# A change to a kernel

A Trainium2 kernel in raw Bass. Each change is traced through the code before it is run; then its result is given, and at the end why.

## The inputs

From the reference program:

~~~python
kernel_name = 'mk_conv_preact_d2_conv_nchw96_7a4a91'
~~~

The reference program's inputs, by name, type and shape:

~~~text
x: float32 [2, 96, 256, 256]
L0_conv_norm1_w: float32 [96]
L0_conv_norm1_b: float32 [96]
L0_conv_wq: float32 [96, 64]
L0_conv_wk: float32 [96, 64]
L0_conv_wv: float32 [96, 96]
L0_conv_wproj: float32 [96, 96]
L0_conv_norm2_w: float32 [96]
L0_conv_norm2_b: float32 [96]
L0_conv_fc1_w: float32 [96, 192]
L0_conv_fc1_b: float32 [192]
L0_conv_dw_w: float32 [192, 1, 5, 5]
L0_conv_dw_b: float32 [192]
L0_conv_fc2_w: float32 [192, 96]
L0_conv_fc2_b: float32 [96]
L1_conv_f_w: float32 [96, 96]
L1_conv_f_b: float32 [96]
L1_conv_v_w: float32 [96, 96]
L1_conv_v_b: float32 [96]
L1_conv_proj_w: float32 [96, 96]
L1_conv_proj_b: float32 [96]
L1_conv_sim_alpha: float32 [1]
L1_conv_sim_beta: float32 [1]
~~~

## The kernel

This version passes the check below. Parts that the changes do not touch are left out, as marked.

~~~python
from contextlib import ExitStack
import numpy as np
import concourse.bass as bass
from concourse import mybir
F32 = mybir.dt.float32
BF16 = mybir.dt.bfloat16
ALU = mybir.AluOpType
ACT = mybir.ActivationFunctionType
AX = mybir.AxisListType
B, C, H, W = 2, 96, 256, 256
PS, STEP = 16, 14
NWIN = 19
LAST = H - PS
HEADS, DQ, DV = 4, 16, 24
TOK = PS * PS
GROUP = 3
MLP = 192
PIX = H * W
# ... lines 19 to 21 left out
        @block.gpsimd
        def _(pool):
            for s in semaphores:
                pool.sem_inc(s, BASE)
def constants():
    eye = np.eye(128, dtype=np.float32)
    centre = np.eye(C, dtype=np.float32) - np.float32(1.0 / C)
# ... lines 29 to 36 stand in the diff
    line[2, 2:] = 0.5
# ... lines 38 to 44 stand in the diff
        xin = ctx.enter_context(nc.sbuf_tensor("gn_xin", [C, 2, CH], F32))
        stats = ctx.enter_context(nc.sbuf_tensor("gn_stats", [C, B * PIX // FM, 6], F32))
        loaded = [ctx.enter_context(nc.semaphore(f"gn_loaded{i}")) for i in range(2)]
        read = ctx.enter_context(nc.semaphore("gn_read"))
        aggregated = ctx.enter_context(nc.semaphore("gn_aggregated"))
        block = ctx.enter_context(nc.Block())
        rows = H // PART
        steps = B * PART
        def part(m):
            b, q = m // PART, m % PART
            return x[bass.ds(b, 1), :, bass.ds(q * rows, rows), :].rearrange("a c r w -> (a c) (r w)")
        @block.sync
        def _(sp):
            for i in range(2):
                sp.dma_start(xin[:, i, :], part(i)).then_inc(loaded[i], 16)
            with sp.Fori(0, steps // 2 - 1) as s:
                for i in range(2):
                    sp.wait_ge(read, 2 * s + i + 1)
                    sp.dma_start(xin[:, i, :], part(2 * s + (i + 2))).then_inc(loaded[i], 16)
        @block.vector
        def _(dve):
            per = CH // FM
            with dve.Fori(0, steps // 2) as s:
                for i in range(2):
                    dve.wait_ge(loaded[i], 16 * s + 16)
# ... lines 70 to 73 left out
            for b in range(B):
                n = PIX // FM
                dve.bn_aggr(t["mean_var"][:, b, :], stats[:, b * n:(b + 1) * n, :]).then_inc(aggregated, 1)
            dve.wait_ge(aggregated, B)
def attention_setup(nc, p, t):
    with ExitStack() as ctx:
        def sb(name, shape, dt=F32):
            return ctx.enter_context(nc.sbuf_tensor("as_" + name, shape, dt))
        m2 = sb("m2", [C, 2, B])
        avg = sb("avg", [C, 2, B])
        sq = sb("sq", [C, B])
# ... lines 85 to 91 stand in the diff
        loaded = ctx.enter_context(nc.semaphore("as_loaded"))
        dch = ctx.enter_context(nc.semaphore("as_vector_done"))
        pch = ctx.enter_context(nc.semaphore("as_products_done"))
# ... lines 95 to 125 stand in the diff
            act.activation(sd[:], sq[:], ACT.Sqrt, bias=eps[:]).then_inc(ach, 1)
        @block.tensor
        def _(pe):
# ... lines 129 to 136 stand in the diff
            pe.wait_ge(dch, 9)
            pe.matmul(ps[0:C, 3, 0:B], t["centre"][:], t["gn_shift"][:], start=True, stop=True).then_inc(pch, 1)
        @block.vector
        def _(dve):
            n = [0]
            def link(ins):
                n[0] += 1
                ins.then_inc(dch, 1)
                dve.wait_ge(dch, n[0])
            mv = t["mean_var"]
            dve.wait_ge(loaded, 16 * nload)
            link(dve.tensor_tensor(m2[:, 1, :], mv[:, :, 0], mv[:, :, 0], ALU.mult))
            dve.tensor_copy(m2[:, 0, :], mv[:, :, 0])
            link(dve.tensor_tensor(m2[:, 1, :], m2[:, 1, :], mv[:, :, 1], ALU.add))
            dve.wait_ge(pch, 1)
            dve.tensor_copy(avg[:].rearrange("p a b -> p (a b)"), ps[0:C, 0, 0:2 * B]).then_inc(dch, 1)
            n[0] += 1
            dve.wait_ge(dch, n[0])
            dve.tensor_tensor(sq[:], avg[:, 0, :], avg[:, 0, :], ALU.mult).then_inc(ach, 1)
# ... lines 156 to 164 stand in the diff
            dve.wait_ge(pch, 3)
            link(dve.tensor_copy(t["cen_shift"][:], ps[0:C, 3, 0:B]))
# ... lines 167 to 174 stand in the diff
    CK = 512
    NTOK = 16 * W
    NCK = NTOK // CK
    NT = NTOK // 128
    with ExitStack() as ctx:
        sems = []
        def sb(name, shape, dt=F32):
            return ctx.enter_context(nc.sbuf_tensor("ln_" + name, shape, dt))
        def sem(name):
            sems.append(ctx.enter_context(nc.semaphore("ln_" + name)))
            return sems[-1]
        xin = sb("xin", [C, 2, NTOK])
        z = sb("z", [C, 2, NTOK])
        sq = sb("sq", [C, 2, CK])
        sd = sb("sd", [128, NT])
        rs = sb("rs", [128, NT])
        psum = ctx.enter_context(nc.psum_tensor("ln_ps", [128, 8, 512], F32))
        x_loaded = [ctx.enter_context(nc.semaphore(f"ln_x_loaded{i}")) for i in range(2)]
        stored = [[ctx.enter_context(nc.semaphore(f"ln_stored{i}_{half}")) for half in range(2)] for i in range(2)]
        cen_done, cs_done, sq_done, var_done, sd_done, rs_done, bc_done, z_done = (
            sem(s) for s in ("cen_done", "cs_done", "sq_done", "var_done", "sd_done", "rs_done", "bc_done", "z_done"))
        start_semaphores(nc, sems)
        block = ctx.enter_context(nc.Block())
        def rows_of(a, b, r):
            return a[b, :, bass.ds(r * 16, 16), :].rearrange("c r w -> c (r w)")
# ... lines 200 to 209 left out
        def _(sp):
            def step(u, b, r, k, stats, products):
                if stats:
                    sp.wait_ge(cen_done, BASE + (k - 1) * NCK)
                    sp.dma_start(xin[:, u, :], rows_of(x, b, r)).then_inc(x_loaded[u], 16)
            steps(sp, step)
        @block.gpsimd
        def _(pool):
            def step(u, b, r, k, stats, products):
                if stats:
                    for half in range(2):
                        pool.wait_ge(z_done, BASE + k * NCK + (half + 1) * (NCK // 2))
                        pool.dma_start(ydr[b, :, bass.ds(r * 16 + half * 8, 8), :].rearrange("c r w -> c (r w)"),
                                       z[:, u, half * (NTOK // 2):(half + 1) * (NTOK // 2)]).then_inc(stored[u][half], 16)
            steps(pool, step)
            for i in range(2):
                for half in range(2):
                    pool.wait_ge(stored[i][half], 8 * B * groups)
        @block.tensor
        def _(pe):
            def step(u, b, r, k, stats, products):
                base, was = k * NCK, (k - 1) * NCK
                def variance(c):
# ... lines 233 to 235 left out
                    for s in range(CK // 128):
# ... lines 237 to 239 left out
                if stats:
                    pe.wait_ge(x_loaded[u], 8 * (k - u) + 16)
                for c in range(NCK):
                    if stats:
                        if c >= 3:
                            pe.wait_ge(cs_done, BASE + base + (c - 2))
                        pe.matmul(psum[0:C, c % 3, :], t["cen_w"][:, b, :], xin[:, u, c * CK:(c + 1) * CK], start=True, stop=True).then_inc(cen_done, 1)
                        if c >= 1:
                            variance(c - 1)
                    if products:
# ... lines 250 to 252 left out
                        for s in range(CK // 128):
                            m = pe.matmul(psum[0:C, 4 + c % 4, 128 * s:128 * s + 128],
                                          rs[:, 4 * c + s:4 * c + s + 1].to_broadcast([128, C]), t["eye"][:], start=True, stop=True)
# ... lines 256 to 261 left out
        def _(act):
            def step(u, b, r, k, stats, products):
# ... lines 264 to 266 left out
                for c in range(NCK):
                    if c % (NCK // 2) == 0:
                        act.wait_ge(stored[u][c // (NCK // 2)], 8 * (k - u))
                    act.wait_ge(cen_done, BASE + base + (c + 1))
                    act.activation(z[:, u, c * CK:(c + 1) * CK], psum[0:C, c % 3, :], ACT.Identity, bias=t["cen_shift"][:, b:b + 1]).then_inc(cs_done, 1)
# ... lines 272 to 275 left out
        def _(dve):
            def step(u, b, r, k, stats, products):
                base, was = k * NCK, (k - 1) * NCK
                for c in range(NCK):
                    if stats:
                        dve.wait_ge(cs_done, BASE + base + (c + 1))
                        dve.wait_ge(var_done, BASE + base + (c - 1))
                        zc = z[:, u, c * CK:(c + 1) * CK]
                        dve.tensor_tensor(sq[:, c % 2, :], zc, zc, ALU.mult).then_inc(sq_done, 1)
                    if products:
                        dve.wait_ge(bc_done, BASE + was + (c + 1))
                        zc = z[:, 1 - u, c * CK:(c + 1) * CK]
                        dve.tensor_tensor(zc, psum[0:C, 4 + c % 4, :], zc, ALU.mult).then_inc(z_done, 1)
                if stats:
                    dve.wait_ge(sd_done, BASE + k + 1)
                    dve.wait_ge(bc_done, BASE + base)
                    dve.reciprocal(rs[:], sd[:]).then_inc(rs_done, 1)
            steps(dve, step)
def attention(nc, x, yln, x2, t, batches=B, bands=NWIN):
    VC = 32
# ... lines 296 to 301 stand in the diff
        def sem(name):
            return ctx.enter_context(nc.semaphore("at_" + name))
# ... lines 304 to 310 stand in the diff
        E = sb("E", [128, 2, HEADS, 2 * TOK])
        turned = sb("turned", [128, 2, TOK])
        rden = sb("rden", [128, 2, 8])
        share = sb("share", [128, 2, 8])
        on = sb("on", [128, 2, TOK])
# ... lines 316 to 326 stand in the diff
        max_done, qaug_done, turned_done, rden_done, ot_done = (
# ... lines 328 to 341 stand in the diff
            r = n % NWIN
            return range(0, 8) if r == 0 else range(1, 8) if r < NWIN - 1 else range(7, 8)
        def pieces(n):
            return sum(len(fresh(i)) for i in range(n + 1))
        def carries(n):
            return n + 1 - (n // NWIN + 1)
# ... lines 348 to 353 stand in the diff
                if n:
                    sp.wait_ge(y_turned, YP * n)
                sp.dma_start(rows_in[:], rows_of(yln, n, 0, PS)).then_inc(y_loaded, 16)
# ... lines 357 to 387 stand in the diff
                    if n >= 2:
                        pool.wait_ge(v_done, NWIN * (n - 1))
# ... lines 390 to 395 stand in the diff
                pool.wait_ge(rden_done, m + 1)
                pool.tensor_tensor(share[:, s, :], rden[:, s, :], t["share"][:, 4 * kind(n % NWIN) + kind(w), :], ALU.mult).then_inc(share_done, 1)
                if m >= 2:
                    pool.wait_ge(ot_done, m - 1)
                pool.wait_ge(share_done, m + 1)
                pool.tensor_tensor(on[:, s, :].rearrange("p (a d) -> p a d", d=VC), turned[:, s, :].rearrange("p (a d) -> p a d", d=VC),
                                   share[:, s, :].unsqueeze(2).to_broadcast([128, 8, VC]), ALU.mult).then_inc(on_done, 1)
            def add(m):
                n, w = where(m)
                pool.wait_ge(pr_out, m + 1)
                if w == 0:
                    pool.wait_ge(scaled, pieces(n))
                    if carries(n):
                        pool.wait_ge(carried, carries(n))
                if m:
# ... lines 411 to 420 stand in the diff
                    pool.tensor_copy(acc[:, (n + 1) % 2, 0:(PS - first) * W], acc[:, n % 2, first * W:]).then_inc(carried, 1)
            for piece in range(YP):
# ... lines 423 to 500 stand in the diff
                pe.wait_ge(exp_done, 2 * m + 2)
                pe.wait_ge(v_out, m + 1)
                if m:
                    pe.wait_ge(turned_done, m)
                for z in range(2):
                    for h in range(HEADS):
                        i = pe.matmul(pv_ps[32 * h:32 * h + VC, 0:TOK], vaug[:, m % 2, z, h, :], E[:, m % 2, h, z * TOK:(z + 1) * TOK],
                                      start=(z == 0), stop=(z == 1))
# ... lines 509 to 548 stand in the diff
        def _(dve):
            def maxima(m, p):
                dve.wait_ge(s1_done, 2 * m + p + 1)
                dve.tensor_reduce(mz[:, m % 2].rearrange("p j (h c) -> p h j c", c=32)[:, 2 * p:2 * p + 2, :, DQ],
                                  psum[:, 0:2, :].rearrange("p h (j n) -> p h j n", n=TOK), AX.X, ALU.max).then_inc(max_done, 1)
            def turn(m):
                dve.wait_ge(pv_done, m + 1)
# ... lines 556 to 561 stand in the diff
                dve.wait_ge(on_done, m + 1)
                if m >= 2:
# ... lines 564 to 588 stand in the diff
              "out_shift": ([C, B], F32), "cen_w": ([C, B, C], F32)}
    return {k: ctx.enter_context(nc.sbuf_tensor("t_" + k, s, d)) for k, (s, d) in shapes.items()}
CHK = 512
FG = 16
BLK = 32
OWN = 28
# ... lines 595 to 598 left out
UR = OWN // 2
def conv_constants():
    taps = np.zeros((128, TAPS, 128), np.float32)
# ... lines 602 to 608 left out
def fc1(nc, p, x2, ydr, groups=B * H // FG):
    NTOK = FG * W
    NCK = NTOK // CHK
    NT = NTOK // 128
    with ExitStack() as ctx:
        def sb(name, shape, dt=F32):
            return ctx.enter_context(nc.sbuf_tensor("f1_" + name, shape, dt))
        def sem(name):
            return ctx.enter_context(nc.semaphore("f1_" + name))
# ... lines 618 to 621 left out
        eye = sb("eye", [128, 128])
        centre = sb("centre", [C, C])
# ... lines 624 to 631 left out
        psum = ctx.enter_context(nc.psum_tensor("f1_ps", [128, 8, 512], F32))
        w_loaded, filled, w_set, b_done = sem("w_loaded"), sem("filled"), sem("w_set"), sem("b_done")
        x_loaded = [sem(f"x_loaded{i}") for i in range(2)]
        stored = [sem(f"stored{i}") for i in range(4)]
        cen_done, cs_done, sq_done, var_done, sd_done, rs_done, bc_done, z_done, f_done, y_done = (
            sem(s) for s in ("cen_done", "cs_done", "sq_done", "var_done", "sd_done", "rs_done", "bc_done", "z_done", "f_done", "y_done"))
# ... lines 638 to 646 left out
        def rows_of(a, k):
            return a[bass.ds(k // per, 1), :, bass.ds((k % per) * FG, FG), :].rearrange("a c r w -> (a c) (r w)")
        @block.gpsimd
        def _(pool):
            pool.memset(ones[:], 1.0 / C).then_inc(filled, 1)
            pool.memset(eps[:], 1e-5).then_inc(filled, 1)
            with pool.Fori(0, groups) as k:
                for c in range(NCK):
                    pool.wait_ge(y_done, k * NCK + (c + 1))
                    dst = ydr[:, bass.ds((k % per) * FG + 2 * c, 2), bass.ds(k // per, 1), :]
                    for h in range(2):
                        pool.dma_start(dst[h * C:(h + 1) * C].rearrange("c r b w -> c r (b w)"),
                                       yo[:, c % 4, h, :].rearrange("c (r w) -> c r w", w=W)).then_inc(stored[c % 4], 16)
            for i in range(4):
                pool.wait_ge(stored[i], 64 * groups)
        @block.sync
        def _(sp):
# ... lines 664 to 668 left out
            sp.dma_start(eye[:], p["k_eye"]).then_inc(w_loaded, 16)
            sp.dma_start(centre[:], p["k_centre"]).then_inc(w_loaded, 16)
            for i in range(2):
                sp.dma_start(xin[:, i, :], rows_of(x2, i)).then_inc(x_loaded[i], 16)
            with sp.Fori(0, groups // 2 - 1) as j:
                for u in range(2):
                    k = 2 * j + u
                    sp.wait_ge(cen_done, k * NCK + NCK)
                    sp.dma_start(xin[:, u, :], rows_of(x2, 2 * j + (u + 2))).then_inc(x_loaded[u], 16)
        @block.tensor
        def _(pe):
            pe.wait_ge(w_loaded, 16 * 7)
            pe.wait_ge(filled, 2)
# ... lines 682 to 685 left out
            def step(u, k, stats, products):
# ... lines 687 to 701 left out
                if stats:
                    pe.wait_ge(x_loaded[u], 8 * (k - u) + 16)
                for c in range(NCK):
                    if stats:
                        if c >= 2 or products:
                            pe.wait_ge(cs_done, base + (c - 1))
                        pe.matmul(psum[0:C, c % 2, :], centre[:], xin[:, u, c * CHK:(c + 1) * CHK], start=True, stop=True).then_inc(cen_done, 1)
                        if c >= 1:
                            variance(c - 1)
                    if products:
# ... lines 712 to 716 left out
                        for s in range(CHK // 128):
                            m = pe.matmul(psum[0:C, 3, 128 * s:128 * s + 128], rs[:, 4 * c + s:4 * c + s + 1].to_broadcast([128, C]), eye[:],
# ... lines 719 to 730 left out
        def _(act):
            def step(u, k, stats, products):
                base, was = k * NCK, (k - 1) * NCK
                def gelu(c):
                    act.wait_ge(f_done, was + (c + 1))
                    act.wait_ge(stored[c % 4], 64 * (k - 1) + 32 * (c // 4))
# ... lines 737 to 739 left out
                for c in range(NCK):
                    if stats:
                        act.wait_ge(cen_done, base + (c + 1))
                        act.activation(z[:, u, c * CHK:(c + 1) * CHK], psum[0:C, c % 2, :], ACT.Copy).then_inc(cs_done, 1)
# ... lines 744 to 750 left out
            act.wait_ge(filled, 2)
            steps(act, step)
        @block.vector
        def _(dve):
            dve.wait_ge(b_done, 1)
            dve.wait_ge(w_loaded, 16 * 7)
            dve.tensor_tensor(bias[:], psum[0:C, 3, 0:2], b1[:], ALU.add).then_inc(w_set, 1)
            dve.tensor_scalar(w1[:], w1[:], n2[:, 0:1], None, ALU.mult).then_inc(w_set, 1)
            def step(u, k, stats, products):
                base, was = k * NCK, (k - 1) * NCK
                for c in range(NCK):
                    if stats:
# ... lines 763 to 766 left out
                        dve.tensor_tensor(sq[:, c % 2, :], zc, zc, ALU.mult).then_inc(sq_done, 1)
                    if products:
                        dve.wait_ge(bc_done, was + (c + 1))
                        zc = z[:, 1 - u, c * CHK:(c + 1) * CHK]
                        dve.tensor_tensor(zc, psum[0:C, 3, :], zc, ALU.mult).then_inc(z_done, 1)
# ... lines 772 to 777 left out
def conv(nc, p, ydr, sdr, pairs=NGRP // 2):
    with ExitStack() as ctx:
        def sb(name, shape, dt=F32):
            return ctx.enter_context(nc.sbuf_tensor("cv_" + name, shape, dt))
        def sem(name):
            return ctx.enter_context(nc.semaphore("cv_" + name))
        NS = 3
# ... lines 785 to 791 left out
        yin = sb("yin", [128, NS, B, W + 2 * PAD])
        gl = sb("gl", [128, NS, B * W])
        so = sb("so", [128, NS, B * W])
        psum = ctx.enter_context(nc.psum_tensor("cv_ps", [128, NS, 512], F32))
        w_loaded, filled, chain = sem("w_loaded"), sem("filled"), sem("chain")
        loaded = [sem(f"loaded{i}") for i in range(NS)]
        stored = [sem(f"stored{i}") for i in range(NS)]
        conv_done, gl_done = sem("conv_done"), sem("gl_done")
        summed = sem("summed")
# ... lines 801 to 810 left out
        def _(sp):
            sp.dma_start(taps[:], p["k_taps"]).then_inc(w_loaded, 16)
            sp.wait_ge(filled, 2)
            for c in range(CPB):
                rows = slice(c * BLK, (c + 1) * BLK)
                sp.dma_start(wd[rows, 0:NGRP, :], p["dw_w"].rearrange("(g c) a u v -> c a g (u v)", c=CPB)[c].to_broadcast([BLK, NGRP, TAPS * TAPS])
# ... lines 817 to 883 left out
def fc2(nc, p, x, x2, sdr, x1, tab, edges, batches=B, blocks=NBLK):
    rows = 2 if edges else UR
# ... lines 886 to 888 left out
    with ExitStack() as ctx:
        def sb(nm, shape, dt=F32):
            return ctx.enter_context(nc.sbuf_tensor(name + nm, shape, dt))
        def sem(nm):
            return ctx.enter_context(nc.semaphore(name + nm))
        NB = 1 if edges else 2
# ... lines 895 to 899 left out
        psum = ctx.enter_context(nc.psum_tensor(name + "ps", [128, n_ck, 512], F32))
        w_loaded = sem("w_loaded")
        loaded = [sem(f"loaded{i}") for i in range(NB)]
        stored = [sem(f"stored{i}") for i in range(NB)]
# ... lines 904 to 906 left out
        count = 1 if edges else batches * blocks * 2
# ... lines 908 to 918 left out
        def _(sp):
            sp.dma_start(w2[:], p["fc2_w"].rearrange("(h c) o -> c h o", h=2)).then_inc(w_loaded, 16)
            sp.dma_start(b2[:], p["fc2_b"].rearrange("(c a) -> c a", a=1)).then_inc(w_loaded, 16)
            def unit(n, u, b, t):
                if edges:
                    for i, (b, e) in enumerate(side):
                        at = slice(i * CHK, (i + 1) * CHK)
# ... lines 926 to 980 left out
        def _(act):
            def unit(n, u, b, t):
                act.wait_ge(x1_done, n * n_ck + 2 * n_ck)
                if edges:
                    for i, (b, e) in enumerate(side):
                        at = slice(i * CHK, (i + 1) * CHK)
# ... lines 987 to 1006 left out
EM = CH_HEADS * NCTR
REG = H // 2
NREG = B * 4
NFC = 2 * C + EM
# ... lines 1011 to 1016 left out
def cluster_tables(nc, ctx):
    shapes = {"rhs": [C + 1, NREG, NFC], "value_centres": [EM, NREG, C], "eye": [128, 128], "proj": [C, C], "proj_b": [C, 1],
              "beta": [128, 1], "own_channels": [EM, C]}
    return {k: ctx.enter_context(nc.sbuf_tensor("c_" + k, s, F32)) for k, s in shapes.items()}
def cluster_setup(nc, p, tab, t):
    with ExitStack() as ctx:
        def sb(name, shape, dt=F32):
            return ctx.enter_context(nc.sbuf_tensor("cs_" + name, shape, dt))
# ... lines 1025 to 1031 left out
        scale = sb("scale", [C + 1, B])
        shift = sb("shift", [C, B])
        group = sb("group", [C, C])
# ... lines 1035 to 1048 left out
        psum = ctx.enter_context(nc.psum_tensor("cs_ps", [128, 8, 512], F32))
        loaded = ctx.enter_context(nc.semaphore("cs_loaded"))
# ... lines 1051 to 1106 left out
        def _(dve):
            n = [0]
            def link(ins):
                n[0] += 1
                ins.then_inc(dch, 1)
                dve.wait_ge(dch, n[0])
            def staged():
                dve.sem_inc(stage, 1)
            rows = H // 4
# ... lines 1116 to 1164 left out
def cluster(nc, x1, out, t, halves=B * 2):
# ... lines 1166 to 1174 left out
    with ExitStack() as ctx:
        def sb(name, shape, dt=F32):
            return ctx.enter_context(nc.sbuf_tensor("cl_" + name, shape, dt))
        def sem(name):
            return ctx.enter_context(nc.semaphore("cl_" + name))
# ... lines 1180 to 1198 left out
        psum = ctx.enter_context(nc.psum_tensor("cl_ps", [128, 8, 512], F32))
        loaded = [sem(f"loaded{i}") for i in range(2)]
        stored = [sem(f"stored{i}") for i in range(2)]
        filled, aggs = sem("filled"), sem("aggs")
# ... lines 1203 to 1212 left out
        def rows(a, f, v):
# ... lines 1214 to 1313 left out
        def _(dve):
# ... lines 1315 to 1321 left out
            with dve.Fori(0, halves) as f:
# ... lines 1323 to 1337 left out
                    def link(ins):
                        done[1] += 1
                        ins.then_inc(chain, 1)
                        dve.wait_ge(chain, done[0] + done[1])
# ... lines 1342 to 1382 left out
                with dve.Fori(0, UNITS // 2) as j:
                    for u in range(2):
                        wait_x(dve, f, 1, j, u)
                        dve.wait_ge(stored[u], f * (8 * UNITS) + j * 16)
                        for half in range(2):
                            dve.wait_ge(y_done, f * HP + j * 4 + (2 * u + half + 1))
                            at = slice(512 * half, 512 * half + 512)
# ... lines 1390 to 1406 left out
def program(nc, p, out):
    x = p["x"]
    yln = nc.dram_tensor("y_attention", (B, C, H, W), F32).ap()
    x2 = nc.dram_tensor("x2", (B, C, H, W), F32).ap()
# ... lines 1411 to 1421 left out
    with ExitStack() as ctx:
        tab = {"row_sums": ctx.enter_context(nc.sbuf_tensor("row_sums", [C, B * H, 4], F32)),
               "squares": ctx.enter_context(nc.sbuf_tensor("squares", [C, B, 2 * NBLK + 2], F32))}
# ... lines 1425 to 1450 left out
~~~

## The check

Each version is built for the chip and then run in the instruction-level simulator with its race detector on. The run must end, and the outputs must be finite and agree with the reference within bounds. A version can fail by a data race, a semaphore race, a deadlock, NaN or inf, wrong values, a read of memory that it has not written, or a refusal by the build. The simulator fills memory that was never written with NaN and refuses most reads of bytes that still belong to an earlier tile. The race detector takes semaphore waits and drains, with what follows from them, as order. Queue order serves between TensorE's matmuls and transposes, except in the row-tile case below; on another engine it does not order a compute instruction's write after an earlier compute instruction's read, whatever the distance. It also counts as data races, when nothing orders them, two engines on one PSUM bank and 32-partition quadrant, reads included; two matmuls from different row tiles of one tiling mode into one bank and quadrant; and two Pool instructions in which different Q7 cores both read or both write the same 16 partitions, the cores being counted from each operand's start partition. A wait on an engine's compute instruction covers its earlier compute instructions. Most reads of SBUF or PSUM bytes last written under another tensor's name are refused, padding included.

## Change 1, to the kernel above

~~~diff
--- before.py
+++ after.py
@@ -29,8 +29,8 @@
     group = np.zeros((C, C), np.float32)
     for g in range(C // GROUP):
         group[g * GROUP:(g + 1) * GROUP, g * GROUP:(g + 1) * GROUP] = 1.0 / GROUP
-    one_row = np.zeros((1, 128), np.float32)
-    one_row[0, DQ::32] = 1.0
+    one_rows = np.zeros((128, 1), np.float32)
+    one_rows[DQ::32] = 1.0
     line = np.ones((4, PS), np.float32)
     line[1:, 0:2] = 0.5
     line[0:2, STEP:] = 0.5
@@ -38,7 +38,7 @@
     line[3, 0:STEP] = 0.5
     share = (line[:, None, None, :] * line[None, :, :, None]).reshape(16, 8, 32)
     share = np.tile(share.transpose(2, 0, 1), (HEADS, 1, 1))
-    return {"k_eye": eye, "k_centre": centre, "k_group": group, "k_one_row": one_row, "k_share": share}
+    return {"k_eye": eye, "k_centre": centre, "k_group": group, "k_one_rows": one_rows, "k_share": share}
 def group_norm_statistics(nc, x, t):
     CH, PART, FM = 8192, 8, 512
     with ExitStack() as ctx:
@@ -85,7 +85,6 @@
         sd = sb("sd", [C, B])
         group = sb("group", [C, C])
         n1 = sb("n1", [C, 2])
-        one_row = sb("one_row", [C + 1, 128])
         bv = sb("bv", [C, 1])
         eps = sb("eps", [C, 1])
         ps = ctx.enter_context(nc.psum_tensor("as_ps", [128, 4, 512], F32))
@@ -95,31 +94,28 @@
         ach = ctx.enter_context(nc.semaphore("as_roots_done"))
         cleared = ctx.enter_context(nc.semaphore("as_cleared"))
         block = ctx.enter_context(nc.Block())
-        nload = 14
+        nload = 7
         @block.gpsimd
         def _(pool):
-            pool.memset(t["wqk"][:], 0.0).then_inc(cleared, 1)
             pool.memset(t["wproj_heads"][:], 0.0).then_inc(cleared, 1)
             pool.memset(t["eps5"][:], 1e-5).then_inc(cleared, 1)
             pool.memset(eps[:], 1e-5).then_inc(cleared, 1)
             pool.memset(t["ones"][:], 1.0 / C).then_inc(cleared, 1)
         @block.sync
         def _(sp):
-            sp.wait_ge(cleared, 5)
+            sp.wait_ge(cleared, 4)
             for i, name in enumerate(("wq", "wk")):
-                for h in range(HEADS):
-                    sp.dma_start(t["wqk"][0:C, i, 32 * h:32 * h + DQ], p[name][:, h * DQ:(h + 1) * DQ]).then_inc(loaded, 16)
+                sp.dma_start(t["wqk"][0:C, 64 * i:64 * i + 64], p[name]).then_inc(loaded, 16)
             sp.dma_start(t["wv"][:], p["wv"]).then_inc(loaded, 16)
             sp.dma_start(t["wproj"][:], p["wproj"]).then_inc(loaded, 16)
             sp.dma_start(n1[:, 0:1], p["norm1_w"].rearrange("(c a) -> c a", a=1)).then_inc(loaded, 16)
             sp.dma_start(n1[:, 1:2], p["norm1_b"].rearrange("(c a) -> c a", a=1)).then_inc(loaded, 16)
             sp.dma_start(group[:], p["k_group"]).then_inc(loaded, 16)
-            sp.dma_start(one_row[C:C + 1, :], p["k_one_row"]).then_inc(loaded, 16)
             for h in range(HEADS):
                 sp.dma_start(t["wproj_heads"][32 * h:32 * h + DV, :], p["wproj"][h * DV:(h + 1) * DV, :]).then_inc(loaded, 16)
-            for k in ("eye", "centre", "share"):
+            for k in ("eye", "centre", "share", "one_rows"):
                 sp.dma_start(t[k][:], p["k_" + k]).then_inc(loaded, 16)
-        nload += 7
+        nload += 8
         @block.scalar
         def _(act):
             act.wait_ge(dch, 4)
@@ -129,8 +125,7 @@
             pe.wait_ge(loaded, 16 * nload)
             pe.wait_ge(dch, 2)
             pe.matmul(ps[0:C, 0, 0:2 * B], group[:], m2[:].rearrange("p a b -> p (a b)"), start=True, stop=True).then_inc(pch, 1)
-            for i in range(2):
-                pe.matmul(ps[C:C + 1, 1, 128 * i:128 * i + 128], n1[:, 1:2], t["wqk"][0:C, i, :], start=True, stop=True)
+            pe.matmul(ps[C:C + 1, 1, 0:128], n1[:, 1:2], t["wqk"][0:C, :], start=True, stop=True)
             pe.matmul(ps[0:C, 1, 256:257], t["wv"][:], n1[:, 1:2], start=True, stop=True).then_inc(pch, 1)
             pe.wait_ge(dch, 6)
             pe.matmul(ps[0:C, 2, 0:1], t["wproj"][:], bv[:], start=True, stop=True)
@@ -156,9 +151,9 @@
             dve.wait_ge(ach, 1)
             link(dve.tensor_tensor(sq[:], avg[:, 1, :], sq[:], ALU.subtract))
             dve.wait_ge(pch, 2)
-            link(dve.tensor_scalar(t["wqk"][C:C + 1, 0, :], ps[C:C + 1, 1, 0:128], 0.25, None, ALU.mult))
+            link(dve.tensor_scalar(t["wqk"][C:C + 1, 0:64], ps[C:C + 1, 1, 0:64], 0.25, None, ALU.mult))
             link(dve.tensor_copy(bv[:], ps[0:C, 1, 256:257]))
-            link(dve.tensor_tensor(t["wqk"][C:C + 1, 1, :], ps[C:C + 1, 1, 128:256], one_row[C:C + 1, :], ALU.add))
+            link(dve.tensor_copy(t["wqk"][C:C + 1, 64:128], ps[C:C + 1, 1, 64:128]))
             dve.wait_ge(ach, 2)
             link(dve.reciprocal(t["gn_scale"][:], sd[:]))
             link(dve.scalar_tensor_tensor(out=t["gn_shift"][:], in0=avg[:, 0, :], scalar=-1.0, in1=t["gn_scale"][:], op0=ALU.mult, op1=ALU.mult))
@@ -167,8 +162,8 @@
             for b in range(B):
                 link(dve.tensor_tensor(t["out_shift"][:, b:b + 1], ps[0:C, 2, 0:1], t["gn_shift"][:, b:b + 1], ALU.add))
                 link(dve.tensor_scalar(t["cen_w"][:, b, :], t["centre"][:], t["gn_scale"][:, b:b + 1], None, ALU.mult))
-            link(dve.tensor_scalar(t["wqk"][0:C, 0, :], t["wqk"][0:C, 0, :], n1[:, 0:1], 0.25, ALU.mult, ALU.mult))
-            link(dve.tensor_scalar(t["wqk"][0:C, 1, :], t["wqk"][0:C, 1, :], n1[:, 0:1], None, ALU.mult))
+            link(dve.tensor_scalar(t["wqk"][0:C, 0:64], t["wqk"][0:C, 0:64], n1[:, 0:1], 0.25, ALU.mult, ALU.mult))
+            link(dve.tensor_scalar(t["wqk"][0:C, 64:128], t["wqk"][0:C, 64:128], n1[:, 0:1], None, ALU.mult))
             link(dve.tensor_scalar(t["wv"][:], t["wv"][:], n1[:, 0:1], None, ALU.mult))
             link(dve.tensor_scalar(t["neg_eye"][:], t["eye"][:], -1.0, None, ALU.mult))
 def layer_norm(nc, x, ydr, t, groups=H // 16):
@@ -296,6 +291,7 @@
     NB = batches * bands
     NW = NB * NWIN
     YP = 8
+    CK = W * PS // YP
     with ExitStack() as ctx:
         def sb(name, shape, dt=F32):
             return ctx.enter_context(nc.sbuf_tensor("at_" + name, shape, dt))
@@ -304,7 +300,9 @@
         rows_in = sb("rows_in", [C, PS * W])
         y = sb("y", [C + 1, 2, W * PS])
         acc = sb("acc", [C, 2, PS * W])
-        qk = sb("qk", [128, 3, 2, TOK])
+        packed = sb("packed", [128, 2, 2 * CK])
+        q = sb("q", [128, 2, W * PS])
+        k = sb("k", [128, 2, W * PS])
         qaug = sb("qaug", [128, 2, TOK])
         mz = sb("mz", [128, 2, 2, 128], BF16)
         vaug = sb("vaug", [128, 2, 2, HEADS, VC])
@@ -316,11 +314,12 @@
         ot = sb("ot", [128, 2, TOK])
         prs = sb("prs", [C, 2, TOK])
         psum = ctx.enter_context(nc.psum_tensor("at_ps", [128, 8, 512], F32))
-        qk_ps, vt_ps, pv_ps, pr_ps = psum[:, 4, :], psum[:, 5, :], psum[:, 6, :], psum[:, 7, :]
-        upper = qk[:].bitcast(BF16).rearrange("p b z (n two) -> p b z n two", two=2)[:, :, :, :, 1]
+        t_ps, pv_ps, lin_ps = psum[:, 0, :], psum[:, 6, :], psum[:, 7, :]
+        q_upper, k_upper = (a[:].bitcast(BF16).rearrange("p b (n two) -> p b n two", two=2)[:, :, :, 1] for a in (q, k))
         filled, stored = sem("filled"), sem("stored")
         x_loaded = [sem(f"x_loaded{i}") for i in range(2)]
         y_loaded, y_turned = sem("y_loaded"), sem("y_turned")
+        spread = [sem(f"spread{i}") for i in range(2)]
         qk_done, v_done, s1_done, t_done, s2_done, pv_done, proj_done = (
             sem(s) for s in ("qk_done", "v_done", "s1_done", "t_done", "s2_done", "pv_done", "proj_done"))
         qk_out, v_out, exp_done, pr_out = sem("qk_out"), sem("v_out"), sem("exp_done"), sem("pr_out")
@@ -328,14 +327,15 @@
             sem(s) for s in ("max_done", "qaug_done", "turned_done", "rden_done", "ot_done"))
         share_done, on_done, added, scaled, carried = (sem(s) for s in ("share_done", "on_done", "added", "scaled", "carried"))
         block = ctx.enter_context(nc.Block())
+        TRANSFERS = 2 * HEADS
         def at(w):
             return LAST if w == NWIN - 1 else w * STEP
         def where(m):
             return m // NWIN, m % NWIN
         def window(a, s, w):
             return a[:, s, :].rearrange("p (r c) -> p r c", c=W)[:, :, at(w):at(w) + PS]
-        def tokens(s, w, first, count):
-            return y[:, s, PS * at(w) + first:PS * at(w) + first + count]
+        def tokens(w, first=0, count=TOK):
+            return slice(PS * at(w) + first, PS * at(w) + first + count)
         def kind(w):
             return 0 if w == 0 else 1 if w < NWIN - 2 else 2 if w == NWIN - 2 else 3
         def fresh(n):
@@ -348,6 +348,9 @@
         def rows_of(a, n, first, count):
             b, r = n // NWIN, n % NWIN
             return a[b, :, at(r) + first:at(r) + first + count, :].rearrange("c r w -> c (r w)")
+        def chunk_at(n):
+            nb, w = where(n)
+            return (nb + 1, w - 3) if n < NW and nb + 1 < NB and 3 <= w < 3 + YP else None
         @block.sync
         def _(sp):
             def load_y(n):
@@ -357,31 +360,49 @@
             def load_x(n):
                 first = 2 * fresh(n)[0]
                 sp.dma_start(acc[:, n % 2, first * W:], rows_of(x, n, first, PS - first)).then_inc(x_loaded[n % 2], 16)
+            def spread_heads(n, i):
+                pair = n * (YP // 2) + i
+                sp.wait_ge(qk_out, 2 * pair + 2)
+                if i == 0 and n >= 2:
+                    sp.wait_ge(s2_done, NWIN * (n - 1))
+                cols = slice(2 * CK * i, 2 * CK * (i + 1))
+                for z, to in enumerate((q, k)):
+                    for h in range(HEADS):
+                        sp.dma_start(to[32 * h:32 * h + DQ, n % 2, cols],
+                                     packed[64 * z + DQ * h:64 * z + DQ * h + DQ, pair % 2, :]).then_inc(spread[pair % 2], 16)
             load_y(0)
             load_x(0)
             load_x(1)
             load_y(1)
-            for n in range(NB):
-                r = n % NWIN
+            sp.wait_ge(filled, 6)
+            for i in range(YP // 2):
+                spread_heads(0, i)
+            for n in range(NB + 1):
+                if n + 1 < NB:
+                    spread_heads(n + 1, 0)
+                if n >= 1:
+                    r = (n - 1) % NWIN
+                    sp.wait_ge(added, NWIN * n)
+                    rows = STEP if r < NWIN - 2 else 2 if r == NWIN - 2 else PS
+                    sp.dma_start(rows_of(x2, n - 1, 0, rows), acc[:, (n - 1) % 2, 0:rows * W]).then_inc(stored, 16)
+                if n + 1 < NB:
+                    spread_heads(n + 1, 1)
+                    spread_heads(n + 1, 2)
+                if n >= 1:
+                    sp.wait_ge(stored, 16 * n)
+                    if n + 1 < NB:
+                        if carries(n):
+                            sp.wait_ge(carried, carries(n))
+                        load_x(n + 1)
+                if n + 1 < NB:
+                    spread_heads(n + 1, 3)
                 if n + 2 < NB:
                     load_y(n + 2)
-                sp.wait_ge(added, NWIN * (n + 1))
-                rows = STEP if r < NWIN - 2 else 2 if r == NWIN - 2 else PS
-                sp.dma_start(rows_of(x2, n, 0, rows), acc[:, n % 2, 0:rows * W]).then_inc(stored, 16)
-                sp.wait_ge(stored, 16 * (n + 1))
-                if n + 2 < NB:
-                    if carries(n + 1):
-                        sp.wait_ge(carried, carries(n + 1))
-                    load_x(n + 2)
         @block.gpsimd
         def _(pool):
             pool.memset(vaug[:], 1.0).then_inc(filled, 1)
             pool.memset(mz[:], 0.0).then_inc(filled, 1)
-            def scale(n, piece):
-                b = n // NWIN
-                rows = acc[:, n % 2, piece * 2 * W:(piece + 1) * 2 * W]
-                pool.wait_ge(x_loaded[n % 2], 16 * (n // 2 + 1))
-                pool.tensor_scalar(rows, rows, t["gn_scale"][:, b:b + 1], t["out_shift"][:, b:b + 1], ALU.mult, ALU.add).then_inc(scaled, 1)
+            pool.memset(q[:], 0.0).then_inc(filled, 1)
             def turn_columns(n, piece):
                 if piece == 0:
                     pool.wait_ge(y_loaded, 16 * (n + 1))
@@ -390,6 +411,11 @@
                 cols = slice(piece * (W // YP), (piece + 1) * (W // YP))
                 pool.tensor_copy(y[0:C, n % 2, :].rearrange("p (c r) -> p c r", r=PS)[:, cols, :],
                                  rows_in[:].rearrange("p (r c) -> p c r", c=W)[:, cols, :]).then_inc(y_turned, 1)
+            def scale(n, piece):
+                b = n // NWIN
+                rows = acc[:, n % 2, piece * 2 * W:(piece + 1) * 2 * W]
+                pool.wait_ge(x_loaded[n % 2], 16 * (n // 2 + 1))
+                pool.tensor_scalar(rows, rows, t["gn_scale"][:, b:b + 1], t["out_shift"][:, b:b + 1], ALU.mult, ALU.add).then_inc(scaled, 1)
             def normalise(m):
                 s = m % 2
                 n, w = where(m)
@@ -411,10 +437,6 @@
                     pool.wait_ge(added, m)
                 a = window(acc, n % 2, w)
                 pool.tensor_tensor(a, prs[:, m % 2, :].rearrange("p (r c) -> p r c", c=PS), a, ALU.add).then_inc(added, 1)
-                if 1 <= w < 1 + YP and n + 1 < NB:
-                    turn_columns(n + 1, w - 1)
-                if 10 <= w < 18 and n + 1 < NB and w - 10 < len(fresh(n + 1)):
-                    scale(n + 1, fresh(n + 1)[w - 10])
                 if w == NWIN - 1 and n % NWIN < NWIN - 1:
                     first = STEP if n % NWIN < NWIN - 2 else 2
                     pool.wait_ge(added, m + 1)
@@ -423,78 +445,92 @@
                 turn_columns(0, piece)
             for piece in fresh(0):
                 scale(0, piece)
-            for i in range(2, NW + 3):
-                if i - 2 < NW:
-                    normalise(i - 2)
-                if i >= 3:
-                    add(i - 3)
+            for n in range(NW + 5):
+                if 0 <= n - 3 < NW:
+                    normalise(n - 3)
+                if n >= 5:
+                    add(n - 5)
+                nb, w = where(n)
+                if nb + 1 < NB:
+                    if 2 <= w < 2 + YP:
+                        turn_columns(nb + 1, w - 2)
+                    if w >= 11 and w - 11 < len(fresh(nb + 1)):
+                        scale(nb + 1, fresh(nb + 1)[w - 11])
         @block.scalar
         def _(act):
-            def queries_and_keys(m):
-                act.wait_ge(qk_done, m + 1)
-                if m >= 3:
-                    act.wait_ge(s2_done, 2 * m - 4)
-                act.activation(qk[:, m % 3].rearrange("p z n -> p (z n)"), qk_ps, ACT.Copy).then_inc(qk_out, 1)
+            def queries_and_keys(n, c):
+                i = n * YP + c
+                pair = i // 2
+                act.wait_ge(qk_done, i + 1)
+                if c % 2 == 0 and pair >= 2:
+                    act.wait_ge(spread[pair % 2], 16 * TRANSFERS * (pair // 2))
+                act.activation(packed[:, pair % 2, CK * (c % 2):CK * (c % 2) + CK], lin_ps, ACT.Copy).then_inc(qk_out, 1)
             def values(m):
                 act.wait_ge(v_done, m + 1)
                 if m >= 2:
                     act.wait_ge(pv_done, m - 1)
                 act.activation(vaug[:, m % 2, :, :, 0:DV].rearrange("p z h d -> p (z h) d"),
-                               vt_ps[:, 0:2 * C].rearrange("p (a d) -> p a d", d=DV), ACT.Copy).then_inc(v_out, 1)
+                               lin_ps[:, 0:2 * C].rearrange("p (a d) -> p a d", d=DV), ACT.Copy).then_inc(v_out, 1)
             def exponential(m, p):
-                act.wait_ge(s2_done, 2 * m + p + 1)
+                act.wait_ge(s2_done, m + 1)
                 if m >= 2:
                     act.wait_ge(pv_done, m - 1)
-                act.activation(E[:, m % 2, 2 * p:2 * p + 2, :], psum[:, 2:4, :], ACT.Exp).then_inc(exp_done, 1)
+                act.activation(E[:, m % 2, 2 * p:2 * p + 2, :], psum[:, 2 + 2 * p:4 + 2 * p, :], ACT.Exp).then_inc(exp_done, 1)
             def projected(m):
                 act.wait_ge(proj_done, m + 1)
                 if m >= 2:
                     act.wait_ge(added, m - 1)
-                act.activation(prs[:, m % 2, :].rearrange("p (r c) -> p c r", c=PS), pr_ps[0:C, 0:TOK].rearrange("p (c r) -> p c r", r=PS),
+                act.activation(prs[:, m % 2, :].rearrange("p (r c) -> p c r", c=PS), lin_ps[0:C, 0:TOK].rearrange("p (c r) -> p c r", r=PS),
                                ACT.Copy).then_inc(pr_out, 1)
-            act.wait_ge(filled, 3)
-            queries_and_keys(0)
-            for n in range(NW + 3):
+            act.wait_ge(filled, 6)
+            for c in range(YP):
+                queries_and_keys(0, c)
+            for n in range(NW + 5):
+                if chunk_at(n):
+                    queries_and_keys(*chunk_at(n))
                 if 0 <= n - 1 < NW:
+                    exponential(n - 1, 0)
                     values(n - 1)
-                    exponential(n - 1, 0)
-                if n + 1 < NW:
-                    queries_and_keys(n + 1)
-                if n >= 3:
-                    projected(n - 3)
-                if 0 <= n - 1 < NW:
                     exponential(n - 1, 1)
+                if n >= 5:
+                    projected(n - 5)
         @block.tensor
         def _(pe):
-            def queries_and_keys(m):
+            def lin_free(v, i, m):
+                if v > 0:
+                    pe.wait_ge(v_out, v)
+                if i > 0:
+                    pe.wait_ge(qk_out, i)
+                if m > 0:
+                    pe.wait_ge(pr_out, m)
+            def queries_and_keys(n, c):
+                pe.wait_ge(y_turned, YP * n + c + 1)
+                pe.matmul(lin_ps, t["wqk"][:], y[:, n % 2, CK * c:CK * c + CK], start=True, stop=True).then_inc(qk_done, 1)
+            def scores_for_max(m, p):
                 n, w = where(m)
-                if w == 0:
-                    pe.wait_ge(y_turned, YP * (n + 1))
-                if m:
-                    pe.wait_ge(qk_out, m)
-                for z in range(2):
-                    i = pe.matmul(qk_ps[:, z * TOK:(z + 1) * TOK], t["wqk"][:, z, :], tokens(n % 2, w, 0, TOK), start=True, stop=True)
-                i.then_inc(qk_done, 1)
-            def scores_for_max(m, p):
                 if p == 0:
-                    pe.wait_ge(qk_out, m + 1)
-                if m or p:
-                    pe.wait_ge(max_done, 2 * m + p)
+                    if m:
+                        pe.wait_ge(qaug_done, m)
+                    if w == 0:
+                        for i in range(2):
+                            pe.wait_ge(spread[i], 16 * TRANSFERS * (YP // 4) * (n + 1))
+                else:
+                    pe.wait_ge(max_done, 2 * m + 1)
                 for j in range(2):
                     for g in range(2):
                         rows = slice(32 * (2 * p + g), 32 * (2 * p + g) + 32)
-                        i = pe.matmul(psum[:, g, TOK * j:TOK * j + TOK], upper[rows, m % 3, 0, 128 * j:128 * j + 128],
-                                      upper[rows, m % 3, 1, :], start=True, stop=True)
+                        i = pe.matmul(psum[:, g, TOK * j:TOK * j + TOK], q_upper[rows, n % 2, tokens(w, 128 * j, 128)],
+                                      k_upper[rows, n % 2, tokens(w)], start=True, stop=True)
                 i.then_inc(s1_done, 1)
-            def scores(m, p):
-                if p == 0:
-                    pe.wait_ge(qaug_done, m + 1)
-                if m or p:
-                    pe.wait_ge(exp_done, 2 * m + p)
+            def scores(m):
+                n, w = where(m)
+                pe.wait_ge(qaug_done, m + 1)
+                if m:
+                    pe.wait_ge(exp_done, 2 * m)
                 for j in range(2):
-                    for g in range(2):
-                        rows = slice(32 * (2 * p + g), 32 * (2 * p + g) + 32)
-                        i = pe.matmul(psum[:, 2 + g, TOK * j:TOK * j + TOK], qk[rows, m % 3, 1, 128 * j:128 * j + 128],
+                    for h in range(HEADS):
+                        rows = slice(32 * h, 32 * h + 32)
+                        i = pe.matmul(psum[:, 2 + h, TOK * j:TOK * j + TOK], k[rows, n % 2, tokens(w, 128 * j, 128)],
                                       qaug[rows, m % 2, :], start=True, stop=True)
                 i.then_inc(s2_done, 1)
             def attended(m):
@@ -509,40 +545,40 @@
                 i.then_inc(pv_done, 1)
             def values(m):
                 n, w = where(m)
-                pe.wait_ge(qaug_done, m + 1)
                 for j in range(2):
-                    i = pe.matmul(vt_ps[:, j * C:(j + 1) * C], tokens(n % 2, w, 128 * j, 128)[0:C], t["wv"][:], start=True, stop=True)
+                    i = pe.matmul(lin_ps[:, j * C:(j + 1) * C], y[0:C, n % 2, tokens(w, 128 * j, 128)], t["wv"][:], start=True, stop=True)
                 i.then_inc(v_done, 1)
             def projection(m):
                 pe.wait_ge(ot_done, m + 1)
-                if m:
-                    pe.wait_ge(pr_out, m)
-                pe.matmul(pr_ps[0:C, 0:TOK], t["wproj_heads"][:], ot[:, m % 2, :], start=True, stop=True).then_inc(proj_done, 1)
+                pe.matmul(lin_ps[0:C, 0:TOK], t["wproj_heads"][:], ot[:, m % 2, :], start=True, stop=True).then_inc(proj_done, 1)
             def maxima(m):
                 pe.wait_ge(max_done, 2 * m + 2)
-                if m:
-                    pe.wait_ge(v_out, m)
                 for j in range(2):
-                    i = pe.matmul(vt_ps[:, 128 * j:128 * j + 128], mz[:, m % 2, j, :], t["neg_eye"][:], start=True, stop=True)
+                    i = pe.matmul(t_ps[:, 128 * j:128 * j + 128], mz[:, m % 2, j, :], t["neg_eye"][:], start=True, stop=True)
                 i.then_inc(t_done, 1)
-            pe.wait_ge(filled, 3)
-            queries_and_keys(0)
-            for n in range(NW + 3):
+            pe.wait_ge(filled, 6)
+            for c in range(YP):
+                lin_free(0, c, 0)
+                queries_and_keys(0, c)
+            chunks = YP
+            for n in range(NW + 5):
                 if n < NW:
                     scores_for_max(n, 0)
+                if chunk_at(n):
+                    lin_free(0, 0, n - 5)
+                    queries_and_keys(*chunk_at(n))
+                    chunks += 1
+                if 0 <= n - 1 < NW:
+                    scores(n - 1)
+                    lin_free(0, chunks, n - 5)
+                    values(n - 1)
+                if n < NW:
+                    scores_for_max(n, 1)
                 if 0 <= n - 2 < NW:
                     attended(n - 2)
-                if 0 <= n - 1 < NW:
-                    values(n - 1)
-                    scores(n - 1, 0)
-                if n < NW:
-                    scores_for_max(n, 1)
-                if n + 1 < NW:
-                    queries_and_keys(n + 1)
-                if n >= 3:
-                    projection(n - 3)
-                if 0 <= n - 1 < NW:
-                    scores(n - 1, 1)
+                if n >= 5:
+                    lin_free(min(n, NW), 0, n - 5)
+                    projection(n - 5)
                 if n < NW:
                     maxima(n)
         @block.vector
@@ -556,6 +592,7 @@
                 if m >= 2:
                     dve.wait_ge(on_done, m - 1)
                 dve.transpose(turned[:, m % 2, :], pv_ps[:, 0:TOK]).then_inc(turned_done, 1)
+            def denominators(m):
                 dve.wait_ge(turned_done, m + 1)
                 dve.reciprocal(rden[:, m % 2, :], turned[:, m % 2, :].rearrange("p (a d) -> p a d", d=VC)[:, :, DV]).then_inc(rden_done, 1)
             def turn_back(m):
@@ -564,25 +601,30 @@
                     dve.wait_ge(proj_done, m - 1)
                 dve.transpose(ot[:, m % 2, :], on[:, m % 2, :]).then_inc(ot_done, 1)
             def queries_less_maxima(m):
+                n, w = where(m)
                 dve.wait_ge(t_done, m + 1)
                 if m >= 2:
-                    dve.wait_ge(s2_done, 2 * m - 2)
-                dve.tensor_tensor(qaug[:, m % 2, :], vt_ps[:, 0:TOK], qk[:, m % 3, 0, :], ALU.add).then_inc(qaug_done, 1)
+                    dve.wait_ge(s2_done, m - 1)
+                dve.tensor_tensor(qaug[:, m % 2, :], t_ps[:, 0:TOK], q[:, n % 2, tokens(w)], ALU.add).then_inc(qaug_done, 1)
             dve.memset(y[C:C + 1, :, :], 1.0).then_inc(filled, 1)
-            dve.wait_ge(filled, 3)
-            for n in range(NW + 2):
+            for i in range(2):
+                dve.tensor_copy(k[:, i, :], t["one_rows"][:].to_broadcast([128, W * PS])).then_inc(filled, 1)
+            dve.wait_ge(filled, 6)
+            for n in range(NW + 4):
                 if n < NW:
                     maxima(n, 0)
-                if n >= 2:
-                    turn(n - 2)
+                if 0 <= n - 3 < NW:
+                    turn(n - 3)
                 if n < NW:
                     maxima(n, 1)
-                if n >= 2:
-                    turn_back(n - 2)
+                if 0 <= n - 3 < NW:
+                    denominators(n - 3)
                 if n < NW:
                     queries_less_maxima(n)
+                if 0 <= n - 4 < NW:
+                    turn_back(n - 4)
 def attention_tables(nc, ctx):
-    shapes = {"mean_var": ([C, B, 2], F32), "wqk": ([C + 1, 2, 128], F32), "wv": ([C, C], F32), "wproj": ([C, C], F32),
+    shapes = {"mean_var": ([C, B, 2], F32), "wqk": ([C + 1, 128], F32), "one_rows": ([128, 1], F32), "wv": ([C, C], F32), "wproj": ([C, C], F32),
               "wproj_heads": ([128, C], F32), "share": ([128, 16, 8], F32),
               "eye": ([128, 128], F32), "neg_eye": ([128, 128], BF16), "centre": ([C, C], F32),
               "ones": ([C, 1], F32), "eps5": ([128, 1], F32), "gn_scale": ([C, B], F32), "gn_shift": ([C, B], F32), "cen_shift": ([C, B], F32),
~~~

### Trace

1. Hunks in order.
- Constants: `k_one_row` [1,128] becomes `k_one_rows` [128,1].
- Setup: `wqk` is packed to [C+1,128] with q in 0:64 and k in 64:128. Load, clear and matmul counts change.
- Attention buffers: `qk` goes; `packed`, `q`, `k` arrive. Banks: `t_ps` 0 (shared with the maxima scores), scores 2 to 5, `pv_ps` 6, `lin_ps` 7.
- SP: `spread_heads`, a new loop over NB+1, `filled` at 6.
- Pool: `turn_columns` and `scale` move to the outer loop; lags become 3 and 5.
- ACT: chunked q/k into `packed`; `exponential` reads `2 + 2 * p:4 + 2 * p`.
- PE: `lin_free`, chunks, whole `scores(m)`, lag 5.
- DVE: `denominators` split off, `turn_back` lag 4, `k` filled by copy. Table shapes change.

2. Do the setup counts agree? The first group of loads is wq, wk, wv, wproj, n1 twice and group, which is 7. Then come 4 head loads plus eye, centre, share and one_rows, which is 8. That gives 15 = 7 + 8. Four memsets match `sp.wait_ge(cleared, 4)`. DVE links: 2 after m2, 3 avg, 4 sq, 5 q row, 6 bv, 7 k row, 8 reciprocal, 9 gn_shift. PE's waits on 6 and 9 still name bv and gn_shift. The in-place scaling of `wqk[0:C]` follows `dve.wait_ge(pch, 3)`, after PE's raw read. Counts agree.

3. Is the packed layout right? PE output partition is 64z + 16h + d. The DMA reads `packed[64 * z + DQ * h: ...]` into `to[32 * h:32 * h + DQ]`. Row 32h+16 of `k` is 1 from `one_rows[DQ::32]`. Row 32h+16 of `q` is 0 from the memset, and `t_ps` adds minus the maximum there. `one_rows` is loaded in setup, before this stage. The values are sound.

4. Space per partition: rows_in 16384, y 32768, acc 32768, packed 8192, q and k 65536, qaug 2048, mz 1024, vaug 2048, E 16384, turned, on, ot and prs 8192, rden and share 128. The sum is 185472 bytes. The tables take a little over 4 KiB, against about 212992 usable. No 5 KiB dispute arises.

5. `filled`: Pool gives 3 (vaug, mz, q) and DVE gives 1 + 2. All waits name 6, and each engine issues its own increments before waiting. It closes.

6. Could SP stall the chain? In iteration 1 SP issues `spread_heads(2, 0)` after `qk_out` 2*8+2 = 18, chunks made at w 3 and 4 of band 1. Its `s2_done` wait is 19, already passed in band 1. It then waits for `added` 19, which Pool gives at index 18+5 = 23, w = 4. Pair 2 of the band (w = 7) needs pair 0 spread; pair 3 (w = 9) needs pair 1 spread, issued just after `added` 19. `load_x(2)` waits `stored` 16 and `carried` 1, the latter produced at index 23. Scaling begins at w = 11. `load_y(3)` needs `y_turned` 24, given by w = 9 of band 1. No cycle appears.

7. Is `packed` reused safely? For pair >= 2 ACT waits `16 * TRANSFERS * (pair // 2)` with 8 transfers per pair. For pair 2 that is 128, all of pair 0. The next DMA on that semaphore needs `qk_out` from ACT after that wait, so no mixed increments arise. PE wants 16*8*2 = 256 per semaphore for band 0, which is two pairs. This holds.

8. Bank 0 carries both maxima scores and `t_ps`. `maxima(m)` waits `max_done` 2m+2, so DVE has read banks 0 and 1. `scores_for_max(m+1, 0)` waits `qaug_done` m+1, so DVE has read `t_ps`. Different row tiles use separate banks g, and p = 1 waits `max_done` 2m+1. Banks 2 to 5 hold one head each, guarded by `exp_done` 2m. No collision there.

9. Bank 7 is the riskiest: PE writes chunks, values and projections, ACT reads each. For a middle trip, n = 22 (band 1, w = 3): the last write was `projection(16)` at n = 21, whose read is `pr_out` 17, and `lin_free(0, 0, 17)` waits for it. Before that projection, `lin_free(min(n, NW), 0, ...)` waited `v_out` 21, covering `values(20)`. The steady state closes.

10. What about the first trips, before any projection exists? At n = 1 PE writes `values(0)`. At n = 2 `scores(1)` waits `exp_done` 2, and ACT's order is exponential(0,0), values(0), exponential(0,1), so `values(1)` may write. At n = 3 `chunk_at(3)` returns (1, 0). PE runs `lin_free(0, 0, n - 5)`, that is `lin_free(0, 0, -2)`: all three tests are false and nothing is waited. Then `pe.matmul(lin_ps, ...)` overwrites bank 7. The previous occupant is `values(1)` from n = 2, read by ACT in `values(1)`, whose completion is `v_out` 2.

11. Does something else order that read? PE waits between the two writes:
- `scores_for_max(2, 1)` waits `max_done` 5, DVE only.
- `attended(0)` waits `exp_done` 2 and `v_out` 1, both before ACT's `values(1)`. Its `turned_done` wait is absent at m = 0.
- `maxima(2)` waits `max_done` 6.
- `scores_for_max(3, 0)` waits `qaug_done` 3, from DVE behind `t_done` 3 and `s2_done` 1; DVE has no `turn` before its n = 3 and waits on no ACT semaphore.
- `queries_and_keys(1, 0)` waits `y_turned` 9. That comes from Pool at its n = 2, behind `y_loaded` 32; SP's `load_y(1)` waits `y_turned` 8. Neither touches ACT.

`exp_done` 4, which would cover `values(1)`, is waited only in `scores(2)`, issued after the chunk. Nothing orders ACT's read of `lin_ps[:, 0:2 * C]` before PE's overwrite.

12. At n = 4 the same call passes -1, with `values(2)` unread in the order (`attended(1)` waited only `v_out` 2). At n = 5 it passes 0, with `values(3)` outstanding. From n = 6 the projection closes it. The hole is trips 3, 4 and 5 of the first band, on the very same bytes. The PSUM page of the Trainium skill says such an overlap of TensorE and ScalarE in one bank and quadrant is not arbitrated but raises an error.

13. Remaining places: the DVE split keeps its `turned_done` wait, and `turn_back(m)` needs `on_done` m+1 one trip later. Pool's `y` refill waits `v_done` 19(n-1), and earlier chunk reads precede that on PE. Both close.

14. Forecast: setup, layout, space and liveness hold. The fault is an unordered PE write over ACT's read in bank 7 at n = 3, there on every schedule in the sense that no wait links them, whatever the timing. The simulator's race detector should report a data race.

Verdict before the run: it fails with a data race (chance of passing: 5 in 100).

### Result

The version failed with a data race.

~~~text
PsumBankConflict: PSUM bank conflict (core 0): PE WRITE(at_ps) and the earlier Activation READ(at_ps) both use PSUM bank 7, partitions 0-31, and nothing orders them: the earlier instruction is Activation instruction #302 and engine PE is only synchronized with Activation instructions through #300.
Prior Instruction I-11041 : ACT Activation wait:S[at_v_done]>=2 out=[dt.float32@at_vaug_set+256:[[512, 128], [32, 8], [1, 24]]] in=[dt.float32@at_ps_set+3584:[[4096, 128], [1, 192]], 0, 1, 0] func=ActivationFunctionType.Copy  update:S[at_v_out]++1
Current Instruction I-20535 :  PE Matmult wait:S[at_y_turned]>=9 out=[dt.float32@at_ps_set+3584:[[4096, 128], [1, 512]]] in=[dt.float32@at_y_set+4096:[[8192, 97], [1, 512]], dt.float32@t_wqk_set:[[128, 97], [1, 128]]] start_tensor_calc=True stop_tensor_calc=True tile_size=(128, 128) tile_position=(0, 0)  update:S[at_qk_done]++1
~~~

## Trying a fix

Steps 10 to 12 found it. Activation #302, waiting `at_v_done>=2`, is `values(1)`; the Matmult waiting `at_y_turned>=9` is `queries_and_keys(1, 0)`. PE's order stops at #300, `exponential(0, 1)`. The chunk at trip n must wait for `v_out` n - 1.

~~~diff
--- before.py
+++ after.py
@@ -566,5 +566,5 @@
                     scores_for_max(n, 0)
                 if chunk_at(n):
-                    lin_free(0, 0, n - 5)
+                    lin_free(n - 1, 0, n - 5)
                     queries_and_keys(*chunk_at(n))
                     chunks += 1
~~~

At trip n the latest values in bank 7 are `values(n - 2)`, so `v_out` n - 1 covers trips 3 to 5 and every later chunk. ACT gives that count in its trip n - 1, before it waits for this chunk, so no cycle forms. The waits before values and projection already name the previous occupant. No buffer or increment is added; the remaining risk is a later fault hidden by this early stop. Chance of passing: 88 in 100.

The patched version passed the check.

The pass confirms that a `v_out` count before the chunk orders ACT's reads of `values(1)` to `values(3)` ahead of PE's overwrites; the patched version was not run on a chip. It cures the fault and keeps the change. The forecast's "already name the previous occupant" is false at n = 2: `lin_free` waits no `v_out` before `values(1)`, and `scores(1)` supplies the order through `exp_done` 2.

## Why change 1 failed

By the check's rules, two engines on one PSUM bank and quadrant need an order, reads included. Before the change `qk_ps` had bank 4 to itself, and `vt_ps` in bank 5 was guarded by `pe.wait_ge(v_out, m)` in `maxima`.

On a chip (not run) nothing holds the matmul back, so ACT may read overwritten values or collide, and the page that step 12 cites describes that as an error with wrong data.

The trace in hindsight. Steps 10 and 11 decided it, and step 12 named the other open trips, 4 and 5, which the same edit closes.

Step 11 has one false phrase: `exp_done` 4 "is waited only in `scores(2)`". `attended(1)` at n = 3 waits 2m + 2 = 4 as well, and also `v_out` 2. Both come after the chunk, so the finding stands.

Nothing decisive lay in left-out lines.

To carry over. When several producers are moved into one PSUM bank, or into any one buffer, and a wait's count is an offset such as `n - 5`, evaluate every guard for the first trips, where the count is zero or negative, and name which earlier reader each write still depends on.
